# A change to a kernel

A Trainium2 kernel in raw Bass. Each change is traced through the code before it is run; then its result is given, and at the end why.

## The inputs

The reference program's inputs, by name, type and shape:

~~~text
x: float32 [6250, 64]
src: int32 [206250]
dst: int32 [206250]
edge_attr_64: float32 [206250, 64]
L0_gnn_u: float32 [16, 32]
L0_gnn_W1: float32 [128, 128]
L0_gnn_b1: float32 [128]
L0_gnn_W2: float32 [128, 128]
L0_gnn_b2: float32 [128]
L0_gnn_Wa: float32 [128, 224]
L0_gnn_ba: float32 [128]
L0_gnn_Wb: float32 [64, 128]
L0_gnn_bb: float32 [64]
~~~

## The kernel

This version passes the check below. Parts that the changes do not touch are left out, as marked.

~~~python
import concourse.bass as bass
from concourse import mybir
from contextlib import ExitStack
N, E, D, H, DU = 6250, 206250, 64, 128, 32
P = 128
TILE = 128
TPG = 4
GE = TILE * TPG
RING = 8
NG = -(-E // GE)
NT = NG * TPG
PAIRS = -(-NG // 2)
WIN = 64
GPP = 4
RB = -(-N // (P * 2)) * 2
NROWS = P * RB
RU = -(-N // P)
NKEPT = P * RU
RCH = 4
NCH = -(-RB // RCH)
PIECES = [(0, 4), (4, 8), (8, NCH)]
C = H + 1
SCRAP = N
GRING, GLEAD = 4, 3
NACC = 2
ZLEAD = 4
OLAG = 8
NSETS = 4
ZQ = 5
ZEARLY, ZFIRST = 4, 9
ZAFTER = (1, 2, 2, 2, 1, 1, 1, 1)
EPS = 1e-5
assert ZFIRST + sum(ZAFTER) == ZQ * NSETS and NG <= P * GPP and N + P < NROWS and N + WIN <= NROWS
def chunk_rows(c0, c1):
    return RCH * c0, min(RCH * c1, RB)
def kept_rows(c0, c1):
    return RCH * c0, min(RCH * c1, RU)
FIRST_SORTED, LAST_SORTED = 3, 402
NBIN = RU
LO = P
BA = 7
CAP = 4
OVER = 60
PLACES = NBIN * CAP
HEAD = P - OVER
PW = 2 * P
W = C + 1
SIZES = [32] * 4 + [16] * 4 + [8]
QLAG, VPRE, VREAD, VBC, VMASK, VSUM, VLAG = 6, 3, 7, 6, 7, 8, 5
NS = sum(SIZES) * TPG
PACK = 16
NPACK = NS // PACK
WIDE = PACK * BA
ROUNDS = [[(0, 4), (4, 5)]] + [[(a, a + 4), (a + 4, a + 8)] for a in range(5, 45, 8)] + [[(45, 49), (49, 50)]]
PARTS = [part for parts in ROUNDS for part in parts]
EARLY = 3
DIGITS_AT = (0, PACK * ROUNDS[EARLY][0][0], NS)
OVER_ROWS = len(PARTS) * (PACK // TPG)
HOT_DVE = 4
MAGIC = 12582912.0
PAIR = 2
UNITS = -(-NBIN // PAIR)
UNIT_RING = 3
LATE, LATE_LAG, STEADY = 2, 5, 3
def is_sorted(g):
    return FIRST_SORTED <= g < LAST_SORTED and g % 2 == 1
def is_plain(g):
    return 0 <= g < NG and not is_sorted(g)
PLAIN = [g for g in range(NG) if is_plain(g)]
BINNED = [g for g in range(NG) if is_sorted(g)]
PLAIN_NO = {g: n for n, g in enumerate(PLAIN)}
BINNED_NO = {g: n for n, g in enumerate(BINNED)}
NH = len(BINNED)
NV = NH // 2
BLOCKS = [BINNED[sum(SIZES[:k]):sum(SIZES[:k + 1])] for k in range(len(SIZES))]
FOLD = [max(SIZES) // len(block) for block in BLOCKS]
def src_row(g):
    return g // GPP * GPP + 2 * (g % 2) + g // 2 % 2
def row_pairs():
    pairs = {}
    for g in PLAIN:
        pairs.setdefault(src_row(g) // 2, []).append(g)
    return list(pairs.values())
ROW_PAIRS = row_pairs()
ROW_PAIR_AT = {pair[0]: m for m, pair in enumerate(ROW_PAIRS)}
ROW_PAIR_OF = {g: m for m, pair in enumerate(ROW_PAIRS) for g in pair}
def closes(g):
    return is_sorted(g) and BINNED_NO[g] % 2 == 1
def scatter_table():
    table, used, n = {}, [0] * NSETS, 0
    for s in range(NG + VLAG):
        if closes(s - VLAG):
            k = n % NSETS
            table[s - VLAG, 0] = k, used[k]
            used[k] += 1
            n += 1
        if is_plain(s):
            for t in range(TPG):
                k = n % NSETS
                table[s, t] = k, used[k]
                used[k] += 1
                n += 1
    return table, used
SCATTER, SCATTERS = scatter_table()
def unit_steps():
    at = {}
    late = len(BLOCKS) - LATE
    firsts = [block[-1] + (VREAD + 2 if k < late else LATE_LAG) for k, block in enumerate(BLOCKS)]
    for k in range(STEADY):
        for q in range(UNITS):
            span = firsts[k + 1] - firsts[k]
            at.setdefault(firsts[k] + 2 * (span * q // (2 * UNITS)), []).append((k, q))
    due = 4 * firsts[STEADY]
    for k in range(STEADY, len(BLOCKS)):
        due = max(due, 4 * firsts[k])
        for q in range(UNITS):
            at.setdefault(due // 4, []).append((k, q))
            due += 8 // FOLD[k]
    return at
UNITS_AT = unit_steps()
STEPS = max(max(UNITS_AT) + 2, NG + VSUM + 1)
CONSTS = 16
DERIVED = 6
MASKED = 7
TOP = 190 << 23
XBB_STEP = 200
UNIT_NO = {kq: n for n, kq in enumerate(kq for s in sorted(UNITS_AT) for kq in UNITS_AT[s])}
UNIT_OF = {n: kq for kq, n in UNIT_NO.items()}
APART = NG + 2
ALONE = sum(len(units) for s, units in UNITS_AT.items() if s < APART)
def load_steps():
    at = {}
    for s, units in sorted(UNITS_AT.items()):
        for k, q in units:
            at.setdefault(s + (1 if k >= len(BLOCKS) - LATE else 0), []).append((k, q))
    return at
LOADS_AT = load_steps()
QUARTERS = UNIT_RING * TPG
def ring_table():
    place, freed, arrived, at = {}, {}, {}, 0
# ... lines 141 to 151 left out
        at = (at + size) % QUARTERS
    return place, freed, arrived
def units_until(s):
    return sum(len(u) for at, u in UNITS_AT.items() if at <= s)
def unit_bins(q):
    return PAIR * q, min(PAIR, NBIN - PAIR * q)
UNIT_AT, UNIT_FREED, UNIT_ARRIVED = ring_table()
assert LO * NBIN == NKEPT >= N and OVER + PLACES == PW and 2 * OVER <= P and NH == 2 * NV and NG + max(VSUM, VLAG) < STEPS and NH == sum(SIZES)
assert NBIN == BA * BA and PACK * BA <= P and NS == NPACK * PACK and PARTS[-1][1] == NPACK and (FIRST_SORTED - 1) * TPG + 2 * NS <= NT and all(len(units) == 1 for s, units in UNITS_AT.items() if s < APART)
def build(nc, x, src_cols, dst_cols, src_rows, dst_rows, ea, u, w1t, b1, w2t, b2, wat, ba, wbt, bb, out):
    f32, bf16, i32, u16, u8 = mybir.dt.float32, mybir.dt.bfloat16, mybir.dt.int32, mybir.dt.uint16, mybir.dt.uint8
    ALU = mybir.AluOpType
    ACT = mybir.ActivationFunctionType
    AX = mybir.AxisListType
    ds = bass.ds
    table = nc.dram_tensor("p_table", (NROWS, H), f32, kind="Internal").ap()
    sums = [nc.dram_tensor(f"sums{k}", (NROWS, C), f32, kind="Internal").ap() for k in range(NSETS)]
    rows_src = nc.dram_tensor("rows_src", (P * GPP, GE), u16, kind="Internal").ap()
    rows_dst = nc.dram_tensor("rows_dst", (P, GPP * GE), u8, kind="Internal").ap()
    slots = nc.dram_tensor("slots", (NH, PLACES, TPG * W), f32, kind="Internal").ap()
    ctx = ExitStack()
    with ctx:
        def sb(name, shape, dt):
            return ctx.enter_context(nc.sbuf_tensor(name, shape, dt))
        def sem(name):
            return ctx.enter_context(nc.semaphore(name))
# ... lines 178 to 181 left out
        gS = h_flat[:, 0:2 * GE].rearrange("p (s t e) -> p s t e", s=2, t=TPG)
        gT = h_flat[:, 2 * GE:2 * GE + GE // 2].rearrange("p (t e) -> p t e", t=TPG)
        gB = h_flat[:, 3 * GE:3 * GE + GE // 2].bitcast(u16)
        hT = sb("hT", [P, NCH, RCH // 2, P], f32)
        RW = GPP * GE
        KC = RCH * C
        o1 = RING * GE
        o2 = o1 + 4 * TPG * W
        o3 = o2 + GRING * TPG * H
        SQ = RB * D
        regA = sb("regA", [P, max(2 * RW + SQ, o3, 2 * NACC * NSETS * KC)], f32)
        src_ri = regA[:, 0:RW].bitcast(i32).rearrange("p (b e) -> p b e", e=GE)
        dst_ri = regA[:, RW:2 * RW].bitcast(i32).rearrange("p (b e) -> p b e", e=GE)
        sq = regA[:, 2 * RW:2 * RW + SQ].rearrange("p (r f) -> p r f", f=D)
        far = regA[:, 2 * RW:2 * RW + RW // 2].bitcast(bf16)
        R = regA[:, 0:o1].rearrange("p (q e) -> p q e", q=RING)
        scat = regA[:, o1:o2].rearrange("p (s t c) -> p s t c", s=4, c=W)
        X = regA[:, o2:o3].rearrange("p (s t f) -> p s t f", s=GRING, f=H)
        SA = regA[:, 0:2 * NACC * NSETS * KC].rearrange("p (s k c) -> p s k c", s=NACC, k=NSETS)
        regB = sb("regB", [P, max(RB * H, NBIN * C)], f32)
        p_sb = regB[:, 0:RB * H].rearrange("p (r f) -> p r f", f=H)
        acc = regB[:, 0:NBIN * C].rearrange("p (b c) -> p b c", c=C)
        WC = 4 * GE + 2 * TPG * PW + 4 * TPG * W + UNIT_RING * PAIR * TPG * W + 2 * PAIR * TPG * LO
        regC = sb("regC", [P, WC], f32)
        def parts():
            at = [0]
            def take(width):
                at[0] += width
                assert at[0] <= WC
                return regC[:, at[0] - width:at[0]]
            return take
# ... lines 213 to 219 left out
        S = take(4 * GE).rearrange("p (s t e) -> p s t e", s=4, t=TPG)
        perm = take(2 * TPG * PW).rearrange("p (s t c) -> p s t c", s=2, t=TPG)
        slot_sb = take(4 * TPG * W).rearrange("p (s h t c) -> p s h t c", s=2, h=2, t=TPG)
        BR = take(UNIT_RING * PAIR * TPG * W).rearrange("p (s b t c) -> p s b t c", s=UNIT_RING, b=PAIR, t=TPG)
        oh2 = take(2 * PAIR * TPG * LO).rearrange("p (s b t c) -> p s b t c", s=2, b=PAIR, t=TPG)
        BRq = BR.rearrange("p s b t c -> p (s b t c)").rearrange("p (n x) -> p n x", n=QUARTERS)
        def loaded(m):
            k, at = UNIT_OF[m][0], UNIT_AT[m]
            size = TPG // FOLD[k]
            flat = BRq[:, at:at + size, :].rearrange("p n x -> p (n x)")
            return flat.rearrange("p (b t c) -> p b t c", b=PAIR, t=size)
# ... lines 231 to 240 left out
        srcF = sb("srcF", [P, NT], f32)
        dst8 = sb("dst8", [P, GPP, GE], u8)
        dB = dstR[:, :, :].rearrange("p b e -> p (b e)").bitcast(u8).rearrange("p (s b e) -> p s b e", s=2, b=GPP)
        sB = src16[:, :, :].rearrange("p (s i) e -> p s i e", s=2)
        toscrap = sb("toscrap", [P, NT], f32)
        base = sb("base", [1, P * GPP], i32)
        L = sb("L", [P, RING, H], f32)
# ... lines 248 to 250 left out
        weight25 = sb("weight25", [P, 1], f32)
        extra = sb("extra", [P, 2, TPG], f32)
        idx = sb("idx", [P, RING, TPG], i32)
        gidx = sb("gidx", [P, GRING, TPG], i32)
        A = sb("A", [P, 2, TPG, NBIN], bf16)
        rank = sb("rank", [P, 2, TPG], f32)
        over = sb("over", [P, 2, 2 * TPG - 1], bf16)
# ... lines 258 to 260 left out
        V = sb("V", [P, 2, W], f32)
# ... lines 262 to 278 left out
        zeros = sb("zeros", [P, NROWS // P // ZQ * C], f32)
        ident = sb("ident", [P, P], f32)
# ... lines 281 to 304 left out
        mode = sb("mode", [1, 1], i32)
        rc = sb("rc", [P, 2, 2, RCH], f32)
        bank = ctx.enter_context(nc.psum_tensor("bank", [P, 8, 512], f32))
# ... lines 308 to 311 left out
        def psUnit(m):
            return bank[:, 1 if m < ALONE else 2 + (m - ALONE) % 4, 0:PAIR * C]
        def psL1(s):
            return bank[:, 2 + s, :]
        def psL2(s):
            return bank[:, 4 + s, :]
        psSum = bank[:, 6:8, 0:2 * W]
        def psSlot(t):
            return bank[:, 6 + t % 2, 0:2 * W].rearrange("p (h c) -> p h c", h=2)
        psSlots = bank[:, 6:8, 0:2 * W].rearrange("p t (h c) -> p t h c", h=2)
        def psZ(c):
            return bank[:, (2, 3, 6, 7)[c % 4], :]
# ... lines 324 to 339 left out
        act_step = sem("act_step")
# ... lines 341 to 354 left out
        rows_stored = sem("rows_stored")
# ... lines 356 to 363 left out
        biasz_ready = sem("biasz_ready")
        ea_in = [sem(f"ea_in{q}") for q in range(4)]
        win_in = [sem(f"win_in{q}") for q in range(RING)]
        dB_in = [sem(f"dB_in{q}") for q in range(2)]
        sB_in = [sem(f"sB_in{q}") for q in range(2)]
# ... lines 369 to 372 left out
        mask_ready = sem("mask_ready")
        extra_ready = sem("extra_ready")
        idx_ready = sem("idx_ready")
# ... lines 376 to 381 left out
        scat_ready = sem("scat_ready")
        added = [sem(f"added{k}") for k in range(NSETS)]
        gidx_ready = sem("gidx_ready")
        gathered = [sem(f"gathered{s}") for s in range(GRING)]
        acc_in = [sem(f"acc_in{s}") for s in range(NACC)]
        acc_second = sem("acc_second")
# ... lines 388 to 435 left out
        block = ctx.enter_context(nc.Block())
        def wait(eng, s, value):
            if value > 0:
                eng.wait_ge(s, value)
        def landed(eng, g, t):
            if (g, t) in SCATTER:
                k, n = SCATTER[g, t]
                eng.wait_ge(added[k], 16 * (n + 1))
        def summed(eng, g):
            if is_plain(g):
                eng.wait_ge(sum_done, PLAIN_NO[g] + 1)
            elif is_sorted(g):
                eng.wait_ge(slot_done, TPG * (BINNED_NO[g] + 1))
        @block.sync
        def _(sp):
            x_v = x[0:NKEPT, :].rearrange("(p r) f -> p r f", p=P)
            table_v = table[0:NKEPT, :].rearrange("(p r) f -> p r f", p=P)
            def zero(k):
                q = k % ZQ
                sp.dma_start(sums[k // ZQ][q * NROWS // ZQ:(q + 1) * NROWS // ZQ, :].rearrange("(p b) c -> p (b c)", p=P), zeros[:, :]).then_inc(set_zeroed[k // ZQ], 16)
            def store_p(n):
                c0, c1 = PIECES[n]
                r0, r1 = kept_rows(c0, c1)
                sp.wait_ge(p_ready, c1)
                sp.dma_start(table_v[:, r0:r1, :], p_sb[:, r0:r1, :]).then_inc(table_stored, 16)
# ... lines 461 to 468 left out
            for k in range(ZEARLY):
                zero(k)
            sp.dma_start(L[0:D, :, :], w1t[D:2 * D, :].unsqueeze(1).broadcast_to([D, RING, H])).then_inc(w2_in, 16)
            sp.dma_start(w2[:, :], w2t).then_inc(w2_in, 16)
            with nc.allow_non_contiguous_dma("first dst of each group"):
# ... lines 474 to 478 left out
            sp.dma_start(wb[:, :], wbt).then_inc(wz_in, 16)
            sp.dma_start(bbb[:, :], bb.partition_broadcast(P)).then_inc(wz_in, 16)
            for k in range(ZEARLY, ZFIRST):
                zero(k)
            store_p(0)
            sp.wait_ge(dst8_ready, 1)
            sp.dma_start(rows_dst, dst8[:, :, :].rearrange("p b e -> p (b e)")).then_inc(rows_stored, 16)
            store_p(1)
            sp.wait_ge(src16_ready, 1)
            sp.dma_start(rows_src.rearrange("(p b) e -> p b e", b=GPP), src16[:, :, :]).then_inc(rows_stored, 16)
            store_p(2)
            sp.wait_ge(base_in, 16)
            sp.wait_ge(w2_in, 32)
            for s in range(STEPS):
                if s < NG:
                    if s % 2 == 0:
                        wait(sp, l1_done, s - RING + 2)
                        sp.dma_start(R[0:D, s % RING:s % RING + 2, :], ea[s // 2].rearrange("f (q e) -> f q e", q=2)).then_inc(ea_in[(s // 2) % 4], 16)
                    if s == 0:
                        sp.wait_ge(act_step, 1)
                        sp.wait_ge(rows_stored, 32)
                    if s % GPP == 0:
                        i = s // GPP
                        wait(sp, oh_ready, sum(1 for g in range(GPP * (i - 1)) if not is_sorted(g)))
                        wait(sp, oh_act_ready, sum(1 for g in range(GPP * (i - 1)) if is_sorted(g)))
                        sp.dma_start(dB[D:P, i % 2, :, :].rearrange("p b e -> p (b e)"), rows_dst[i].partition_broadcast(P - D)).then_inc(dB_in[i % 2], 16)
                    wait(sp, l1_done, s - RING + 1)
                    if s == 0:
                        sp.wait_ge(table_stored, 16 * len(PIECES))
                        sp.wait_ge(ends_zeroed, 32)
                    row = sp.value_load(base[0:1, s:s + 1], min_val=0, max_val=N - 1)
                    sp.dma_start(L[D:P, s % RING, :], table[ds(row, WIN), :]).then_inc(win_in[s % RING], 16)
                    if s in ROW_PAIR_AT:
                        m = ROW_PAIR_AT[s]
                        if m >= 2:
                            sp.wait_ge(mask_ready, PLAIN_NO[ROW_PAIRS[m - 2][-1]] + 1)
                        r = src_row(s) // 2 * 2
                        sp.dma_start(sB[:, m % 2, :, :].rearrange("p i e -> p (i e)"), rows_src[r:r + 2, :].rearrange("(a i) e -> a (i e)", a=1).broadcast_to([P, 2 * GE])).then_inc(sB_in[m % 2], 16)
                    if s < len(ZAFTER):
                        for k in range(sum(ZAFTER[:s]), sum(ZAFTER[:s + 1])):
                            zero(ZFIRST + k)
                if is_sorted(s - QLAG):
                    n = BINNED_NO[s - QLAG]
                    sp.wait_ge(slot_ready, 2 * (n + 1))
# ... lines 523 to 536 left out
                    h0, n = BINNED_NO[block[0]], len(block)
                    folded = slots.rearrange("n p (f x) -> n (p f) x", f=FOLD[k])
                    rows = CAP * FOLD[k]
                    for i in range(nb):
                        sp.dma_start(loaded(m)[0:rows * n, i, :, :].rearrange("p t c -> p (t c)"),
                                     folded[h0:h0 + n, rows * (b + i):rows * (b + i + 1), :]).then_inc(unit_in[UNIT_AT[m]], 16)
            for k in range(NSETS):
                sp.wait_ge(added[k], 16 * SCATTERS[k])
            sums_v = [sums[k][0:NKEPT, :].rearrange("(p r) c -> p (r c)", p=P) for k in range(NSETS)]
            out_v = out[0:NKEPT, :].rearrange("(p r) f -> p r f", p=P)
            for c in range(NCH + OLAG):
                if 2 <= c < NCH and c % 2 == 0:
                    wait(sp, s2_done, c - 2)
                    r0, r1 = kept_rows(c, min(c + 2, NCH))
                    for k in range(NSETS):
                        sp.dma_start(SA[:, c // 2 % NACC, k, 0:(r1 - r0) * C], sums_v[k][:, r0 * C:r1 * C]).then_inc(acc_in[c // 2 % NACC], 16)
                if c < 2:
                    r0, r1 = kept_rows(c, c + 1)
                    for k in range(NSETS // 2):
                        sp.dma_start(SA[:, 0, k, c * KC:(c + 1) * KC], sums_v[k][:, r0 * C:r1 * C]).then_inc((acc_in[0], acc_second)[c], 16)
                if c >= OLAG:
                    n = c - OLAG
                    sp.wait_ge(o_ready, n + 1)
                    r0, r1 = kept_rows(n, n + 1)
                    sp.dma_start(out_v[:, r0:r1, :], o_sb[:, r0:r1, :]).then_inc(stored, 16)
            sp.wait_ge(stored, 16 * NCH)
        @block.gpsimd
        def _(pool):
            nc.gpsimd.memset(w1x[:, :, :], 0.0).then_inc(w_zeroed, 1)
            nc.gpsimd.memset(wax[:, :, :], 0.0).then_inc(w_zeroed, 1)
            nc.gpsimd.memset(ident[:, :], 0.0).then_inc(consts, 1)
            nc.gpsimd.memset(tri[:, :], 1.0).then_inc(consts, 1)
            nc.gpsimd.memset(onesf[:, :], 1.0).then_inc(consts, 1)
            nc.gpsimd.memset(onesb[:, :], 1.0).then_inc(consts, 1)
            nc.gpsimd.memset(h2[:, :, :, H:W], 1.0).then_inc(consts, 1)
            nc.gpsimd.iota(winrow[:, :], [[0, 1]], base=-D, channel_multiplier=1, allow_small_or_imprecise_dtypes=True).then_inc(consts, 1)
            nc.gpsimd.iota(scrapc[:, :], [[0, 1]], base=SCRAP, channel_multiplier=1, allow_small_or_imprecise_dtypes=True).then_inc(consts, 1)
            nc.gpsimd.memset(prefix[:, :], 1.0).then_inc(consts, 1)
            nc.gpsimd.memset(same[:, :, :, :], 0.0).then_inc(consts, 1)
            nc.gpsimd.memset(gpad[:, 0:OVER_ROWS - PACK // TPG], 0.0).then_inc(consts, 1)
            nc.gpsimd.memset(gpad[:, OVER_ROWS:], 0.0).then_inc(consts, 1)
            nc.gpsimd.iota(bins[:, :], [[1, NBIN]], base=0, channel_multiplier=0, allow_small_or_imprecise_dtypes=True).then_inc(consts, 1)
            nc.gpsimd.iota(ranks[:, :], [[1, CAP]], base=64, channel_multiplier=0, allow_small_or_imprecise_dtypes=True).then_inc(consts, 1)
            nc.gpsimd.iota(overs[:, :], [[1, OVER]], base=64, channel_multiplier=0, allow_small_or_imprecise_dtypes=True).then_inc(consts, 1)
            nc.gpsimd.iota(lows[:, :, :], [[1, PAIR], [NBIN, LO]], base=0, channel_multiplier=0, allow_small_or_imprecise_dtypes=True).then_inc(consts, 1)
# ... lines 582 to 600 left out
            G = nc.gpsimd
            bstep = [0]
            def whole(ins):
                bstep[0] += 1
                ins.then_inc(bin_step, 1)
                pool.wait_ge(bin_step, bstep[0])
# ... lines 607 to 636 left out
            def gather(n):
                s = n % GRING
                wait(pool, gathered[s], 16 * TPG * (n // GRING))
                wait(pool, l1_done, n - GRING + 1)
                nc.gpsimd.dma_start(gidx[:, s, :], dst_cols[:, TPG * n:TPG * (n + 1)]).then_inc(gidx_ready, 16)
                pool.wait_ge(gidx_ready, 16 * (n + 1))
                for t in range(TPG):
                    nc.gpsimd.indirect_dma_start(out=X[:, s, t, :], out_offset=None, in_=table,
                                                 in_offset=bass.IndirectOffsetOnAxis(ap=gidx[:, s, t:t + 1], axis=0), bounds_check=last_row).then_inc(gathered[s], 16)
            def general_masks(g, steps=[0]):
                n = BINNED_NO[g]
                def linked(ins):
                    steps[0] += 1
                    ins.then_inc(gstep, 1)
                    pool.wait_ge(gstep, steps[0])
# ... lines 652 to 667 left out
            def scatter_all(g):
                n = BINNED_NO[g]
                pool.wait_ge(slot_ready, 2 * (n + 1))
                if g - 1 >= 0:
                    for k in range(NSETS):
                        before = sum(1 for (q, t), (kk, _) in SCATTER.items() if kk == k and (q < g if is_plain(q) else q + VLAG <= g))
                        wait(pool, added[k], 16 * before)
                for t in range(TPG):
                    nc.gpsimd.indirect_dma_start(out=sums[0], out_offset=bass.IndirectOffsetOnAxis(ap=gsc[:, n % 2, t:t + 1], axis=0),
                                                 in_=slot_sb[:, n % 2, 1, t, 0:C], in_offset=None, bounds_check=bound,
                                                 compute_op=ALU.add).then_inc(gadded, 16)
                    pool.wait_ge(gadded, 16 * (TPG * n + t + 1))
            def zeroed_before(g, t):
                k, n = SCATTER[g, t]
                if n == 0:
                    pool.wait_ge(set_zeroed[k], 16 * ZQ)
# ... lines 684 to 724 left out
        def _(act):
# ... lines 726 to 737 left out
            def square(n):
                r0, r1 = chunk_rows(*PIECES[n])
                act.wait_ge(ln_centred, n + 1)
                nc.scalar.activation(sq[:, r0:r1, :], h_sb[:, r0:r1, :], ACT.Square).then_inc(ln_squared, 1)
            def root(n):
                r0, r1 = chunk_rows(*PIECES[n])
                act.wait_ge(ln_var, n + 1)
                nc.scalar.activation(stat[:, 2, r0:r1], stat[:, 1, r0:r1], ACT.Sqrt, bias=epsc[:, :], scale=1.0 / D).then_inc(ln_std, 1)
            def evac_hT(c):
                r0, r1 = chunk_rows(c, c + 1)
                q = (r1 - r0) // 2
                act.wait_ge(hT_psum, c + 1)
                nc.scalar.activation(hT[:, c, 0:q, :], bank[:, c % 2, 0:q * P].rearrange("p (q e) -> p q e", e=P), ACT.Copy).then_inc(hT_ready, 1)
            def evac_p(c):
                r0, r1 = chunk_rows(c, c + 1)
                act.wait_ge(p_psum, c + 1)
                nc.scalar.activation(p_sb[:, r0:r1, :], bank[:, 2 + c % 2, 0:(r1 - r0) * H].rearrange("p (r f) -> p r f", f=H), ACT.Copy).then_inc(p_ready, 1)
# ... lines 755 to 778 left out
            def evac_slots(g, pair):
                n, t = BINNED_NO[g], 2 * pair
                act.wait_ge(slot_done, TPG * n + t + 2)
                if pair == 0:
                    wait(act, slot_out[n % 2], 32 * (n // 2))
                    wait(act, vpre_ready, n - 1)
                nc.scalar.activation(slot_sb[:, n % 2, :, t:t + 2, :].rearrange("p h t c -> p t h c"), psSlots, ACT.Copy).then_inc(slot_ready, 1)
            def seed(g):
                if g >= 2:
                    act.wait_ge(h2_ready, g - 1)
                nc.scalar.activation(psL2(g % 2).rearrange("p (t f) -> p t f", t=TPG), b2b[:, :].unsqueeze(1).broadcast_to([P, TPG, H]), ACT.Copy).then_inc(seeded, 1)
# ... lines 790 to 793 left out
            for s in range(STEPS):
# ... lines 795 to 820 left out
                if is_sorted(g):
                    n, i = BINNED_NO[g], g // GPP
                    if n == 0:
                        act.wait_ge(oh_bias_ready, 1)
                    act.wait_ge(dB_in[i % 2], 16 * (i // 2 + 1))
                    wait(act, l1_done, g - RING + 1)
                    nc.scalar.activation(R[D:P, g % RING, :], dB[D:P, i % 2, g % GPP, :], ACT.Abs, bias=oh_bias[D:P, :]).then_inc(oh_far, 1)
                if 1 <= s and s + 1 < NG:
                    seed(s + 1)
                if is_sorted(g):
                    act.wait_ge(oh_far, n + 1)
                    nc.scalar.activation(R[D:P, g % RING, :], R[D:P, g % RING, :], ACT.Relu, bias=1.0, scale=-1.0).then_inc(oh_act_ready, 1)
                if closes(s - VSUM):
                    j = BINNED_NO[s - VSUM] // 2
                    act.wait_ge(vsum_done, j + 1)
                    if j >= 4:
                        landed(act, BINNED[2 * (j - 4) + 1], 0)
                    nc.scalar.activation(vscat[:, j % 4, :], psVsum, ACT.Copy).then_inc(vscat_ready, 1)
            for k in range(NSETS):
                act.wait_ge(added[k], 16 * SCATTERS[k])
            for c in range(2):
                r0, r1 = kept_rows(c, c + 1)
                for k in range(NSETS // 2, NSETS):
                    act.dma_start(SA[:, 0, k, c * KC:(c + 1) * KC], sums[k][0:NKEPT, :].rearrange("(p r) c -> p (r c)", p=P)[:, r0 * C:r1 * C]).then_inc((acc_in[0], acc_second)[c], 16)
            for c in range(NCH + 2):
                if c < NCH:
                    r0, r1 = kept_rows(c, c + 1)
                    act.wait_ge(rc_ready, c + 1)
                    wait(act, aggT_psum, c - 1)
                    for r in range(r1 - r0):
                        made = nc.scalar.activation(agg[:, c % 2, r, :], s2[:, c % 2, r * C:r * C + H], ACT.Copy, scale=rc[:, c % 2, 1, r:r + 1])
                    made.then_inc(agg_ready, 1)
                    act.wait_ge(aggT_psum, c + 1)
                    if c >= 2:
# ... lines 855 to 866 left out
        def _(dve):
            VE = nc.vector
            count = [0]
            def link(ins):
                count[0] += 1
                ins.then_inc(dve_step, 1)
                dve.wait_ge(dve_step, count[0])
# ... lines 874 to 882 left out
            def marked(ins):
                count[0] += 1
                ins.then_inc(dve_step, 1)
                return count[0]
            def mean(n):
                r0, r1 = chunk_rows(*PIECES[n])
                dve.wait_ge(x_in[n], 16)
                dve.wait_ge(zeroed, 4)
                link(VE.tensor_reduce(stat[:, 0, r0:r1], x_sb[:, r0:r1, :], axis=AX.X, op=ALU.add))
                return marked(VE.tensor_scalar(stat[:, 3, r0:r1], stat[:, 0, r0:r1], 1.0 / D, None, ALU.mult))
            def centre(n, mean_at):
                r0, r1 = chunk_rows(*PIECES[n])
                dve.wait_ge(dve_step, mean_at)
                VE.tensor_tensor(h_sb[:, r0:r1, :], x_sb[:, r0:r1, :], stat[:, 3, r0:r1].unsqueeze(2).broadcast_to([P, r1 - r0, D]), ALU.subtract).then_inc(ln_centred, 1)
            def spread(n):
                r0, r1 = chunk_rows(*PIECES[n])
                dve.wait_ge(ln_squared, n + 1)
                VE.tensor_reduce(stat[:, 1, r0:r1], sq[:, r0:r1, :], axis=AX.X, op=ALU.add).then_inc(ln_var, 1)
            def scale(n):
                r0, r1 = chunk_rows(*PIECES[n])
                dve.wait_ge(ln_std, n + 1)
                link(VE.reciprocal(stat[:, 4, r0:r1], stat[:, 2, r0:r1]))
                VE.scalar_tensor_tensor(out=h_sb[:, r0:r1, :], in0=h_sb[:, r0:r1, :], scalar=0.0, in1=stat[:, 4, r0:r1].unsqueeze(2).broadcast_to([P, r1 - r0, D]),
                                       op0=ALU.max, op1=ALU.mult).then_inc(h_ready, 1)
# ... lines 907 to 919 left out
            def one_hot(digit, of, c, n):
                a0, a1 = DIGITS_AT[n], DIGITS_AT[n + 1]
                VE.tensor_scalar(digit[:, a0 // PACK:a1 // PACK, c, :], of[:, a0:a1].rearrange("p (n a) -> p n a", a=PACK), float(c), None, ALU.is_equal).then_inc(hot_ready[n], 1)
# ... lines 923 to 958 left out
            VE.scalar_tensor_tensor(out=over4[:, 1, :], in0=over4[:, 0, :], scalar=TPG * PLACES + OVER - 0.5, in1=over4[:, 0, :],
                                    op0=ALU.is_gt, op1=ALU.mult, accum_out=full[:, 0:1]).then_inc(full_ready, 1)
            dve.wait_ge(viol_sum, 1)
            link(VE.tensor_scalar(viol[:, 2:3], bank[:, 2, 0:1], 0.0, None, ALU.is_gt))
            VE.tensor_copy(mode[0:1, 0:1], viol[0:1, 2:3]).then_inc(mode_ready, 1)
            link(VE.scalar_tensor_tensor(out=oh_row[:, :], in0=viol[:, 2:3], scalar=-1e6, in1=winrow[:, :], op0=ALU.mult, op1=ALU.add))
            VE.tensor_scalar(oh_bias[:, :], oh_row[:, :], -1.0, None, ALU.mult).then_inc(oh_bias_ready, 1)
            dve.wait_ge(srcF_ready, 1)
            dve.wait_ge(toscrap_ready, 1)
            def sB_of(g):
                return sB[:, ROW_PAIR_OF[g] % 2, src_row(g) % 2, :]
            def flags_before(k):
                row = over[:, k, 0:TPG].copy()
                return bass.AP(row.tensor, row.offset, [list(row.ap[0]), [1, TPG], [1, TPG - 1]])
            def add_unit(k, q):
                m = UNIT_NO[k, q]
                b, nb = unit_bins(q)
                summed_bins = psUnit(m)[:, 0:nb * C].rearrange("p (b c) -> p b c", c=C)
                dve.wait_ge(unit_done, m + 1)
                if k == 0:
                    VE.tensor_copy(acc[:, b:b + nb, :], summed_bins).then_inc(acc_ready, 1)
                else:
                    dve.wait_ge(acc_ready, UNIT_NO[k - 1, q] + 1)
                    VE.tensor_tensor(acc[:, b:b + nb, :], acc[:, b:b + nb, :], summed_bins, ALU.add).then_inc(acc_ready, 1)
            for s in range(-3, STEPS + 1):
                if is_sorted(s):
                    n = BINNED_NO[s]
                    dve.wait_ge(over_done, n + 1)
                    VE.tensor_tensor(perm[:, n % 2, :, 0:OVER], psOver.unsqueeze(2).broadcast_to([P, TPG, OVER]),
                                     overs[:, :].unsqueeze(1).broadcast_to([P, TPG, OVER]), ALU.is_equal).then_inc(overslot_ready, 1)
                g = s + 1
                if 0 <= g < NG and not is_sorted(g):
                    i = g // GPP
                    dve.wait_ge(dB_in[i % 2], 16 * (i // 2 + 1))
                    wait(dve, l1_done, g - RING + 1)
                    VE.tensor_scalar(R[D:P, g % RING, :], dB[D:P, i % 2, g % GPP, :], oh_row[D:P, :], None, ALU.is_equal).then_inc(oh_ready, 1)
                if is_sorted(g):
                    n = BINNED_NO[g]
# ... lines 997 to 999 left out
                    dve.wait_ge(rank_done, n + 1)
                    VE.tensor_reduce(rank[:, n % 2, :], ranked, axis=AX.X, op=ALU.max).then_inc(rank_ready, 1)
                    wait(dve, slot_done, TPG * (n - 1))
                    VE.tensor_tensor(perm[:, n % 2, :, OVER:PW].rearrange("p t (b j) -> p t b j", j=CAP), ranked.unsqueeze(3).broadcast_to([P, TPG, NBIN, CAP]),
                                     ranks[:, :].unsqueeze(1).unsqueeze(1).broadcast_to([P, TPG, NBIN, CAP]), ALU.is_equal).then_inc(perm_ready, 1)
                    dve.wait_ge(rank_ready, n + 1)
                    wait(dve, over_done, n - 1)
                    VE.tensor_scalar(over[:, n % 2, TPG - 1:2 * TPG - 1], rank[:, n % 2, :], 64.0 + CAP - 0.5, None, ALU.is_gt).then_inc(over_ready, 1)
                    dve.wait_ge(over_ready, n + 1)
                    with nc.allow_low_precision("whole numbers up to 3"):
                        VE.tensor_reduce(earlier[:, n % 2, :], flags_before(n % 2), axis=AX.X, op=ALU.add).then_inc(earlier_ready, 1)
                if closes(s - VMASK):
                    j = BINNED_NO[s - VMASK] // 2
# ... lines 1013 to 1016 left out
                    VE.scalar_tensor_tensor(out=vS[:, j % 2, :], in0=psVrow, scalar=V[:, j % 2, C:W], in1=tri[:, :],
                                            op0=ALU.is_equal, op1=ALU.mult, accum_out=vcnt[:, j % 2:j % 2 + 1]).then_inc(vmask_ready, 1)
                if is_sorted(s + 3):
                    n = BINNED_NO[s + 3]
                    wait(dve, rank_done, n - 1)
                    VE.tensor_tensor(A[:, n % 2, :, :], binF[:, TPG * n:TPG * (n + 1)].unsqueeze(2).broadcast_to([P, TPG, NBIN]),
                                     bins[:, :].unsqueeze(1).broadcast_to([P, TPG, NBIN]), ALU.is_equal).then_inc(A_ready, 1)
                if is_plain(g):
                    n = PLAIN_NO[g]
                    m = ROW_PAIR_OF[g]
                    dve.wait_ge(sB_in[m % 2], 16 * (m // 2 + 1))
                    wait(dve, sum_done, n - 3)
                    VE.tensor_tensor(S[:, n % 4, :, :], sB_of(g).rearrange("p (t e) -> p t e", t=TPG), srcF[:, TPG * g:TPG * (g + 1)].unsqueeze(2).broadcast_to([P, TPG, TILE]),
                                     ALU.is_equal).then_inc(mask_ready, 1)
                if is_plain(s - 3):
                    n = PLAIN_NO[s - 3]
                    dve.wait_ge(scat_ready, n + 1)
                    VE.scalar_tensor_tensor(out=extra[:, n % 2, :], in0=scat[:, n % 4, :, C], scalar=weight25[:, :], in1=toscrap[:, TPG * (s - 3):TPG * (s - 2)],
                                            op0=ALU.is_gt, op1=ALU.mult).then_inc(extra_ready, 1)
                    dve.wait_ge(extra_ready, n + 1)
                    VE.tensor_tensor(idx[:, n % RING, :], extra[:, n % 2, :], srcF[:, TPG * (s - 3):TPG * (s - 2)], ALU.add).then_inc(idx_ready, 1)
                if closes(s - VMASK):
                    j = BINNED_NO[s - VMASK] // 2
                    dve.wait_ge(vmask_ready, j + 1)
                    VE.scalar_tensor_tensor(out=vextra[:, j % 2:j % 2 + 1], in0=vcnt[:, j % 2:j % 2 + 1], scalar=1.5, in1=scrapc[:, :],
                                            op0=ALU.is_gt, op1=ALU.mult).then_inc(vextra_ready, 1)
                    dve.wait_ge(vextra_ready, j + 1)
                    wait(dve, vscat_ready, j - 1)
                    VE.tensor_tensor(vidx[:, j % 6:j % 6 + 1], vextra[:, j % 2:j % 2 + 1], V[:, j % 2, C:W], ALU.max).then_inc(vidx_ready, 1)
                if is_sorted(s - VPRE):
                    n = BINNED_NO[s - VPRE]
# ... lines 1048 to 1054 left out
                    link(VE.tensor_tensor(vhalf[:, :, :], slot_sb[0:OVER, n % 2, 0, 0:2, :], slot_sb[0:OVER, n % 2, 0, 2:4, :], ALU.add))
                    VE.tensor_tensor(V[0:OVER, j % 2, :] if half == 0 else vpre[:, :], vhalf[:, 0, :], vhalf[:, 1, :], ALU.add).then_inc(vpre_ready, 1)
                for k, q in UNITS_AT.get(s - 1, ()):
                    add_unit(k, q)
# ... lines 1059 to 1095 left out
        def _(pe):
            T = nc.tensor
# ... lines 1098 to 1127 left out
            def count_tiles(k):
                if k == 0:
                    pe.wait_ge(hot_ready[0], 2 * BA)
                if k == EARLY:
                    pe.wait_ge(hot_ready[1], 2 * BA)
                wait(pe, spill_ready, k - 1)
                for j, (a0, a1) in enumerate(ROUNDS[k]):
                    for a in range(a0, a1):
                        last = T.matmul(bank[0:WIDE, (0, 6)[k % 2] + j, (a - a0) * WIDE:(a - a0 + 1) * WIDE], A2[:, a, :, :].rearrange("p c a -> p (c a)"),
                                        A1[:, a, :, :].rearrange("p c a -> p (c a)"), start=True, stop=True)
                last.then_inc(spill_psum, 1)
            def add_totals(k):
                if k == 0:
                    pe.wait_ge(group4_ready, 1)
                pe.wait_ge(spill_ready, k + 1)
                for j, (a0, a1) in enumerate(ROUNDS[k]):
                    at = PARTS.index((a0, a1))
                    first = OVER_ROWS - (at + 1) * (PACK // TPG)
                    last = T.matmul(bank[0:OVER_ROWS, 2, 0:(a1 - a0) * WIDE], gpad[:, first:first + OVER_ROWS], spill[0:WIDE, k % 2, j, 0:(a1 - a0) * WIDE],
                                    start=at == 0, stop=at == len(PARTS) - 1)
                last.then_inc(spill_used, 1)
# ... lines 1149 to 1153 left out
            pe.wait_ge(full_ready, 1)
            pe.wait_ge(far_ready, 1)
            T.matmul(bank[:, 2, 0:1], onesf[:, :], viol[:, 1:2], start=True, stop=False)
            T.matmul(bank[:, 2, 0:1], onesf[0:OVER_ROWS, :], full[:, :], start=False, stop=True).then_inc(viol_sum, 1)
            pe.wait_ge(wz_in, 16 * 5)
            pe.wait_ge(w2_in, 32)
            pe.wait_ge(mode_ready, 1)
            pe.wait_ge(biasz_ready, 1)
            def free_sums(g):
                if is_plain(g):
                    pe.wait_ge(scat_ready, PLAIN_NO[g] + 1)
                elif is_sorted(g):
                    pe.wait_ge(slot_ready, 2 * (BINNED_NO[g] + 1))
            def free_row(s):
                wait(pe, vmask_ready, sum(1 for g in BINNED if closes(g) and g <= s - VBC - 1))
            def bin_tile(g, t, general):
                n = BINNED_NO[g]
# ... lines 1171 to 1188 left out
            def add_up(k, q, general):
                m, rows, size = UNIT_NO[k, q], CAP * FOLD[k] * len(BLOCKS[k]), TPG // FOLD[k]
                nb = unit_bins(q)[1]
                pe.wait_ge(oh2_ready, m + 1)
                wait(pe, acc_ready, m if m < ALONE else m - 3)
                for i in range(nb):
                    for t in range(size):
                        last = T.matmul(psUnit(m)[:, i * C:(i + 1) * C], oh2[0:rows, m % 2, i, t, :] if not general else zeros[0:rows, 0:LO],
                                        loaded(m)[0:rows, i, t, 0:C], start=t == 0, stop=t == size - 1)
                last.then_inc(unit_done, 1)
# ... lines 1199 to 1275 left out
            def z_of_h(n):
                if n < NCH:
                    r0, r1 = chunk_rows(n, n + 1)
                    w, q = (r1 - r0) * P, (r1 - r0) // 2
                    for s in range(min(2, RU - r0)):
                        z_half = psZ(n)[:, 0:w].rearrange("p (q s e) -> p q s e", q=q, s=2)[:, :, s, :]
                        T.matmul(z_half, wax[:, s, :], hT[:, n, 0:q, :], start=s == 0, stop=False)
# ... lines 1283 to 1314 left out
def kernel(x, src, dst, edge_attr_64, L0_gnn_u, L0_gnn_W1, L0_gnn_b1, L0_gnn_W2, L0_gnn_b2, L0_gnn_Wa, L0_gnn_ba, L0_gnn_Wb, L0_gnn_bb):
# ... lines 1316 to 1318 left out
    def pad(a, n, fill):
        a = np.asarray(a)
        return np.concatenate([a, np.full((n - a.shape[0],) + a.shape[1:], fill, a.dtype)])
# ... lines 1322 to 1343 left out
    for name, a in arrays.items():
        args[name] = nc.dram_tensor(f"in_{name}", a.shape, mybir.dt.from_np(a.dtype), kind="ExternalInput").ap()
    out = nc.dram_tensor("out", (NROWS, D), mybir.dt.float32, kind="ExternalOutput").ap()
# ... lines 1347 to 1350 left out
~~~

## The check

Each version is built for the chip and then run in the instruction-level simulator with its race detector on. The run must end, and the outputs must be finite and agree with the reference within bounds. A version can fail by a data race, a semaphore race, a deadlock, NaN or inf, wrong values, a read of memory that it has not written, or a refusal by the build. The simulator fills memory that was never written with NaN and refuses most reads of bytes that still belong to an earlier tile.

## Change 1, to the kernel above

~~~diff
--- before.py
+++ after.py
@@ -35,7 +35,7 @@
     return RCH * c0, min(RCH * c1, RB)
 def kept_rows(c0, c1):
     return RCH * c0, min(RCH * c1, RU)
-FIRST_SORTED, LAST_SORTED = 3, 402
+FIRST_SORTED, LAST_SORTED = 3, 398
 NBIN = RU
 LO = P
 BA = 7
@@ -45,9 +45,9 @@
 HEAD = P - OVER
 PW = 2 * P
 W = C + 1
-SIZES = [32] * 4 + [16] * 4 + [8]
+SIZES = [32] * 6 + [6]
 QLAG, VPRE, VREAD, VBC, VMASK, VSUM, VLAG = 6, 3, 7, 6, 7, 8, 5
-NS = sum(SIZES) * TPG
+NS = 200 * TPG
 PACK = 16
 NPACK = NS // PACK
 WIDE = PACK * BA
@@ -61,7 +61,7 @@
 PAIR = 2
 UNITS = -(-NBIN // PAIR)
 UNIT_RING = 3
-LATE, LATE_LAG, STEADY = 2, 5, 3
+LATE, LATE_LAG = 2, 5
 def is_sorted(g):
     return FIRST_SORTED <= g < LAST_SORTED and g % 2 == 1
 def is_plain(g):
@@ -73,7 +73,7 @@
 NH = len(BINNED)
 NV = NH // 2
 BLOCKS = [BINNED[sum(SIZES[:k]):sum(SIZES[:k + 1])] for k in range(len(SIZES))]
-FOLD = [max(SIZES) // len(block) for block in BLOCKS]
+FOLD = [1] * 6 + [4]
 def src_row(g):
     return g // GPP * GPP + 2 * (g % 2) + g // 2 % 2
 def row_pairs():
@@ -102,20 +102,20 @@
                 n += 1
     return table, used
 SCATTER, SCATTERS = scatter_table()
+FIRST_OVER = [(sum(SCATTERS) + k) % NSETS for k in range(NSETS)]
 def unit_steps():
     at = {}
     late = len(BLOCKS) - LATE
     firsts = [block[-1] + (VREAD + 2 if k < late else LATE_LAG) for k, block in enumerate(BLOCKS)]
-    for k in range(STEADY):
+    for k in range(late):
         for q in range(UNITS):
             span = firsts[k + 1] - firsts[k]
             at.setdefault(firsts[k] + 2 * (span * q // (2 * UNITS)), []).append((k, q))
-    due = 4 * firsts[STEADY]
-    for k in range(STEADY, len(BLOCKS)):
-        due = max(due, 4 * firsts[k])
-        for q in range(UNITS):
-            at.setdefault(due // 4, []).append((k, q))
-            due += 8 // FOLD[k]
+    steps = list(range(firsts[late], NG + 2, 2)) + list(range(NG + 2, NG + VSUM - 1))
+    steps += [NG + VSUM - 1 + n // 2 for n in range(LATE * UNITS - len(steps))]
+    for s, kq in zip(steps, ((k, q) for k in range(late, len(BLOCKS)) for q in range(UNITS))):
+        at.setdefault(s, []).append(kq)
+        assert s >= firsts[kq[0]]
     return at
 UNITS_AT = unit_steps()
 STEPS = max(max(UNITS_AT) + 2, NG + VSUM + 1)
@@ -124,6 +124,7 @@
 MASKED = 7
 TOP = 190 << 23
 XBB_STEP = 200
+IDX_FIRST = 5
 UNIT_NO = {kq: n for n, kq in enumerate(kq for s in sorted(UNITS_AT) for kq in UNITS_AT[s])}
 UNIT_OF = {n: kq for kq, n in UNIT_NO.items()}
 APART = NG + 2
@@ -489,31 +490,42 @@
             store_p(2)
             sp.wait_ge(base_in, 16)
             sp.wait_ge(w2_in, 32)
+            def load_src_rows(s):
+                m = ROW_PAIR_AT[s]
+                if m >= 2:
+                    sp.wait_ge(mask_ready, PLAIN_NO[ROW_PAIRS[m - 2][-1]] + 1)
+                r = src_row(s) // 2 * 2
+                sp.dma_start(sB[:, m % 2, :, :].rearrange("p i e -> p (i e)"), rows_src[r:r + 2, :].rearrange("(a i) e -> a (i e)", a=1).broadcast_to([P, 2 * GE])).then_inc(sB_in[m % 2], 16)
+            def load_dst_rows(i):
+                sp.dma_start(dB[D:P, i % 2, :, :].rearrange("p b e -> p (b e)"), rows_dst[i].partition_broadcast(P - D)).then_inc(dB_in[i % 2], 16)
+            def load_ea(s):
+                sp.dma_start(R[0:D, s % RING:s % RING + 2, :], ea[s // 2].rearrange("f (q e) -> f q e", q=2)).then_inc(ea_in[(s // 2) % 4], 16)
+            load_ea(0)
+            sp.wait_ge(act_step, 1)
+            sp.wait_ge(rows_stored, 32)
+            load_dst_rows(0)
+            load_src_rows(0)
+            load_src_rows(1)
+            load_dst_rows(1)
+            load_ea(2)
             for s in range(STEPS):
                 if s < NG:
-                    if s % 2 == 0:
+                    if s % 2 == 0 and s > 2:
                         wait(sp, l1_done, s - RING + 2)
-                        sp.dma_start(R[0:D, s % RING:s % RING + 2, :], ea[s // 2].rearrange("f (q e) -> f q e", q=2)).then_inc(ea_in[(s // 2) % 4], 16)
-                    if s == 0:
-                        sp.wait_ge(act_step, 1)
-                        sp.wait_ge(rows_stored, 32)
-                    if s % GPP == 0:
+                        load_ea(s)
+                    if s % GPP == 0 and s > GPP:
                         i = s // GPP
                         wait(sp, oh_ready, sum(1 for g in range(GPP * (i - 1)) if not is_sorted(g)))
                         wait(sp, oh_act_ready, sum(1 for g in range(GPP * (i - 1)) if is_sorted(g)))
-                        sp.dma_start(dB[D:P, i % 2, :, :].rearrange("p b e -> p (b e)"), rows_dst[i].partition_broadcast(P - D)).then_inc(dB_in[i % 2], 16)
+                        load_dst_rows(i)
                     wait(sp, l1_done, s - RING + 1)
                     if s == 0:
                         sp.wait_ge(table_stored, 16 * len(PIECES))
                         sp.wait_ge(ends_zeroed, 32)
                     row = sp.value_load(base[0:1, s:s + 1], min_val=0, max_val=N - 1)
                     sp.dma_start(L[D:P, s % RING, :], table[ds(row, WIN), :]).then_inc(win_in[s % RING], 16)
-                    if s in ROW_PAIR_AT:
-                        m = ROW_PAIR_AT[s]
-                        if m >= 2:
-                            sp.wait_ge(mask_ready, PLAIN_NO[ROW_PAIRS[m - 2][-1]] + 1)
-                        r = src_row(s) // 2 * 2
-                        sp.dma_start(sB[:, m % 2, :, :].rearrange("p i e -> p (i e)"), rows_src[r:r + 2, :].rearrange("(a i) e -> a (i e)", a=1).broadcast_to([P, 2 * GE])).then_inc(sB_in[m % 2], 16)
+                    if s in ROW_PAIR_AT and s > 1:
+                        load_src_rows(s)
                     if s < len(ZAFTER):
                         for k in range(sum(ZAFTER[:s]), sum(ZAFTER[:s + 1])):
                             zero(ZFIRST + k)
@@ -540,8 +552,6 @@
                     for i in range(nb):
                         sp.dma_start(loaded(m)[0:rows * n, i, :, :].rearrange("p t c -> p (t c)"),
                                      folded[h0:h0 + n, rows * (b + i):rows * (b + i + 1), :]).then_inc(unit_in[UNIT_AT[m]], 16)
-            for k in range(NSETS):
-                sp.wait_ge(added[k], 16 * SCATTERS[k])
             sums_v = [sums[k][0:NKEPT, :].rearrange("(p r) c -> p (r c)", p=P) for k in range(NSETS)]
             out_v = out[0:NKEPT, :].rearrange("(p r) f -> p r f", p=P)
             for c in range(NCH + OLAG):
@@ -549,11 +559,15 @@
                     wait(sp, s2_done, c - 2)
                     r0, r1 = kept_rows(c, min(c + 2, NCH))
                     for k in range(NSETS):
+                        if c == 2:
+                            sp.wait_ge(added[k], 16 * SCATTERS[k])
                         sp.dma_start(SA[:, c // 2 % NACC, k, 0:(r1 - r0) * C], sums_v[k][:, r0 * C:r1 * C]).then_inc(acc_in[c // 2 % NACC], 16)
-                if c < 2:
-                    r0, r1 = kept_rows(c, c + 1)
-                    for k in range(NSETS // 2):
-                        sp.dma_start(SA[:, 0, k, c * KC:(c + 1) * KC], sums_v[k][:, r0 * C:r1 * C]).then_inc((acc_in[0], acc_second)[c], 16)
+                if c == 0:
+                    for k in FIRST_OVER[0::2]:
+                        sp.wait_ge(added[k], 16 * SCATTERS[k])
+                        for b in range(2):
+                            r0, r1 = kept_rows(b, b + 1)
+                            sp.dma_start(SA[:, 0, k, b * KC:(b + 1) * KC], sums_v[k][:, r0 * C:r1 * C]).then_inc((acc_in[0], acc_second)[b], 16)
                 if c >= OLAG:
                     n = c - OLAG
                     sp.wait_ge(o_ready, n + 1)
@@ -836,11 +850,10 @@
                     if j >= 4:
                         landed(act, BINNED[2 * (j - 4) + 1], 0)
                     nc.scalar.activation(vscat[:, j % 4, :], psVsum, ACT.Copy).then_inc(vscat_ready, 1)
-            for k in range(NSETS):
+            for k in FIRST_OVER[1::2]:
                 act.wait_ge(added[k], 16 * SCATTERS[k])
-            for c in range(2):
-                r0, r1 = kept_rows(c, c + 1)
-                for k in range(NSETS // 2, NSETS):
+                for c in range(2):
+                    r0, r1 = kept_rows(c, c + 1)
                     act.dma_start(SA[:, 0, k, c * KC:(c + 1) * KC], sums[k][0:NKEPT, :].rearrange("(p r) c -> p (r c)", p=P)[:, r0 * C:r1 * C]).then_inc((acc_in[0], acc_second)[c], 16)
             for c in range(NCH + 2):
                 if c < NCH:
@@ -980,7 +993,16 @@
                 else:
                     dve.wait_ge(acc_ready, UNIT_NO[k - 1, q] + 1)
                     VE.tensor_tensor(acc[:, b:b + nb, :], acc[:, b:b + nb, :], summed_bins, ALU.add).then_inc(acc_ready, 1)
+            def rows_of(g):
+                n = PLAIN_NO[g]
+                dve.wait_ge(scat_ready, n + 1)
+                VE.scalar_tensor_tensor(out=extra[:, n % 2, :], in0=scat[:, n % 4, :, C], scalar=weight25[:, :], in1=toscrap[:, TPG * g:TPG * (g + 1)],
+                                        op0=ALU.is_gt, op1=ALU.mult).then_inc(extra_ready, 1)
+                dve.wait_ge(extra_ready, n + 1)
+                VE.tensor_tensor(idx[:, n % RING, :], extra[:, n % 2, :], srcF[:, TPG * g:TPG * (g + 1)], ALU.add).then_inc(idx_ready, 1)
             for s in range(-3, STEPS + 1):
+                if is_plain(s - 3) and s <= IDX_FIRST:
+                    rows_of(s - 3)
                 if is_sorted(s):
                     n = BINNED_NO[s]
                     dve.wait_ge(over_done, n + 1)
@@ -1026,15 +1048,11 @@
                     m = ROW_PAIR_OF[g]
                     dve.wait_ge(sB_in[m % 2], 16 * (m // 2 + 1))
                     wait(dve, sum_done, n - 3)
-                    VE.tensor_tensor(S[:, n % 4, :, :], sB_of(g).rearrange("p (t e) -> p t e", t=TPG), srcF[:, TPG * g:TPG * (g + 1)].unsqueeze(2).broadcast_to([P, TPG, TILE]),
-                                     ALU.is_equal).then_inc(mask_ready, 1)
-                if is_plain(s - 3):
-                    n = PLAIN_NO[s - 3]
-                    dve.wait_ge(scat_ready, n + 1)
-                    VE.scalar_tensor_tensor(out=extra[:, n % 2, :], in0=scat[:, n % 4, :, C], scalar=weight25[:, :], in1=toscrap[:, TPG * (s - 3):TPG * (s - 2)],
-                                            op0=ALU.is_gt, op1=ALU.mult).then_inc(extra_ready, 1)
-                    dve.wait_ge(extra_ready, n + 1)
-                    VE.tensor_tensor(idx[:, n % RING, :], extra[:, n % 2, :], srcF[:, TPG * (s - 3):TPG * (s - 2)], ALU.add).then_inc(idx_ready, 1)
+                    for t in range(TPG):
+                        made = VE.tensor_scalar(S[:, n % 4, t, :], sB_of(g)[:, t * TILE:(t + 1) * TILE], srcF[:, TPG * g + t:TPG * g + t + 1], None, ALU.is_equal)
+                    made.then_inc(mask_ready, 1)
+                if is_plain(s - 3) and s > IDX_FIRST:
+                    rows_of(s - 3)
                 if closes(s - VMASK):
                     j = BINNED_NO[s - VMASK] // 2
                     dve.wait_ge(vmask_ready, j + 1)
@@ -1157,8 +1175,10 @@
             T.matmul(bank[:, 2, 0:1], onesf[0:OVER_ROWS, :], full[:, :], start=False, stop=True).then_inc(viol_sum, 1)
             pe.wait_ge(wz_in, 16 * 5)
             pe.wait_ge(w2_in, 32)
+            pe.wait_ge(biasz_ready, 1)
+            for k in range(3):
+                T.matmul(psL1(1), ident[:, :], zeros[:, 0:GE], start=True, stop=True)
             pe.wait_ge(mode_ready, 1)
-            pe.wait_ge(biasz_ready, 1)
             def free_sums(g):
                 if is_plain(g):
                     pe.wait_ge(scat_ready, PLAIN_NO[g] + 1)
~~~

### Trace

1. The diff, in order.
- Constants: `LAST_SORTED` 402 to 398, `SIZES`, `NS = 200 * TPG`, `FOLD`; `STEADY` is dropped.
- `FIRST_OVER` is new; `unit_steps` spreads the late blocks differently; `IDX_FIRST` is new.
- Sync: first loads into R, dB and sB (`ea_in`, `dB_in`, `sB_in`) move ahead of the loop.
- Sync and ACT tail: the wait on all four `added[k]` is split per set, around DMAs into SA (`acc_in`, `acc_second`).
- DVE: `rows_of` (extra, idx) moves earlier for s <= 5; the S mask becomes four `tensor_scalar` instructions.
- PE: three matmuls into `psL1(1)` (bank 3) before `mode_ready`.

2. Constants. NG = 403, so the sorted groups are 3, 5, ..., 397, which is 198; 6*32 + 6 = 198 = NH, and NV = 99. NS = 800 = 50*16, and 8 + 1600 = 1608 <= NT = 1612. The asserts on these hold. Groups 399 and 401 become plain, so there are 205 plain groups. The last block has rows 4*4*6 = 96, within 128 partitions, with `size` = 1.

3. Unit steps. Block ends are 65, 129, 193, 257, 321, 385 and 397, so `firsts` = 74, 138, 202, 266, 330, 390, 402. Block 0 uses 74 + 2*(64q//50), all distinct; block 4 ends at 330 + 56 = 386. The late steps are 390..404 by two (8), 405..409 (5), then two per step from 410 to 427 and one at 428. Block 6 starts at 416 >= 402. Each step below APART = 405 holds one unit. ALONE = 133 and STEPS = 430; late loads reach 429 and `add_unit` ends at s = 429. Block 5 stores its last slot row at 385 + 6 = 391 and its first load is at 391, later in that iteration. `ring_table` is partly left out; the sizes are 4 and then 1 in 12 quarters. Nothing printed breaks here.

4. Row pairs. `ROW_PAIR_AT` has keys 0, 1, 4, 8, ..., 396, 399, 400, 401. At the end m = 100 is [396, 398], 101 is [399], 102 is [400, 402], 103 is [401]. The load at 400 waits for the mask of 398, and the load at 401 for the mask of 399; both masks need only earlier loads. No cycle appears.

5. Preloads. Could `load_ea(2)` overwrite `src_ri`? It writes R slots 2 and 3, floats 1024 to 2047, still in `src_ri`. Sync has already passed `src16_ready`, and `rows_stored` 32 before it. `load_dst_rows(1)` writes the half of dstR that used to be written after `table_stored` too; `rows_stored` 32 covers the store from dst8, and `act_step` is waited for. Any other reader of dstR lies in left-out lines. Increments per semaphore are unchanged: the loop now starts at s = 4 for ea and s = 8 for dB.

6. DVE masks. Each new `tensor_scalar` reads a 128-column slice of sB and a [P, 1] f32 column of srcF and writes one t of S. The increment is on the last of four; the Trainium skill gives VectorE a strict FIFO queue, so the fourth completion covers the others. S slot reuse is behind `sum_done` n - 3. `rows_of` keeps the waits on `scat_ready` and `extra_ready`. At s = 3 to 5 it needs groups 0 to 2 evacuated, and their masks were issued at earlier s. This closes.

7. PE matmuls. ident is 128 by 128, zeros has 10*129 = 1290 columns, and 512 are used: one bank. They sit in bank 3, used by `evac_p` for odd chunks. The setup lines that order PE after that evacuation are left out, so this place stays unsettled.

8. Tail: which scatters end each set? `scatter_table` numbers 204 plain groups before 402, giving 816, plus 99 closing pairs (the last, 397, at s = 402 ahead of the plain tiles). So (402, 0) is n = 915, set 3; (402, 1) set 0; (402, 2) set 1; (402, 3) set 2. The total is 919, so `FIRST_OVER` = [3, 0, 1, 2]. Sync takes sets 3 and 1; ACT takes 0 and 2. `acc_in[0]` and `acc_second` still receive 64 each.

9. Which bytes does SA share? R is floats 0 to 4095; scat starts at o1 = 4096, with 4*130 = 520 floats per slot; X starts at 6176. SA has 1032 floats per set, so slot 0 is 0 to 4127 and slot 1 is 4128 to 8255. Group 402 has plain number 204, so its scat slot is 204 % 4 = 0, floats 4096 to 4615. Does SA[0, 3], floats 3096 to 4127, hit a pending scatter? It touches only tile 0 of that slot, 4096 to 4225, and sync has waited `added[3]`, which covers (402, 0). That early part closes.

10. The slot-1 load. At c = 2, `wait(sp, s2_done, c - 2)` has value 0 and emits nothing. For k = 0 the code does `sp.wait_ge(added[k], 16 * SCATTERS[k])` and then writes `SA[:, c // 2 % NACC, k, 0:(r1 - r0) * C]`: slot 1, set 0, 8*129 = 1032 floats, 4128 to 5159. Tile 3 of scat slot 0 is floats 4486 to 4614 of its 129 scattered columns. Scatter (402, 3) belongs to set 2. By now sync has waited `added[3]`, `added[1]` and `added[0]`, but not `added[2]`; that comes at k = 2, two DMAs later.

11. Could something else order them? ACT waits `added[2]`, but only before its own SA[0, 2] DMA, and sync does not wait on ACT there. Completion of (402, 2) does not show that the later scatter (402, 3) has read its source: the Trainium skill's DMA page says only the full completion semaphore proves a DMA done and that nothing orders DMAs across engines. Reuse guards such as `landed` cover older scat slots, as no plain group follows 402. Unit work on PE and DVE needs no completion of that scatter in any printed line. The removed loop `for k in range(NSETS): sp.wait_ge(added[k], ...)` was what ordered this write. The scatter's own source line is left out, but DVE's `scat[:, n % 4, :, C]` fixes the slot layout.

12. Forecast. The strongest fault is the sync DMA into SA slot 1, set 0, which is unordered against the last scatter's read of scat slot 0, tile 3. It holds on every schedule as a missing ordering, whatever the timing. The bank 3 matmuls are a lesser, unsettled possibility of the same kind. The geometry, unit steps and preloads show no failure, so a data race is expected.

Verdict before the run: it fails with a data race (chance of passing: 14 in 100).

### Result

The version failed with a data race.

~~~text
RaceCondition: Single-core race (core 0)
WRITE(regA) without proper synchronization with prior op READ(regA) that updates added2 to 3680, but this WRITE only waited on added2 >= 3664. Both are SDMA packets (numbered per (queue, engine) ring, over the whole run, in the order their producers registered them): prior is packets on SWDGE queue 0 (qPoolDynamic) engines 0,1,2,3,4,5,6,7,8,9,10,11,12,13,14,15 (#918 on engine 0); current is packets on HWDGE queue of SP (qSPDynamicHW) engines 0,1,2,3,4,5,6,7,8,9,10,11,12,13,14,15 (#1692 on engine 0): different DMA queues, and nothing but a waited semaphore orders packets across queues. Remedy:  [cut]
Prior Instruction I-10982 :  PL DMACopy wait:S[added2]>=3664 out=[dt.float32@sums2_set:[[129, 6400], [1, 129]]] in=[dt.float32@regA_set+4486:[[8256, 128], [1, 129]], dt.int32@idx_set+19:[[32, 128], [1, 1]], R[Pool_bound]] queue=qPoolDynamic mode=Copy oob_is_err=True cce_op=AluOpType.add single_packet=False ant_dge_precooked=False  update:S[added2]+=16
Current Instruction I-8375 :  SP DMACopy wait:S[added0]>=3680 out=[dt.float32@regA_set+4128:[[8256, 128], [1, 1032]]] in=[dt.float32@sums0_set+1032:[[6321, 128], [1, 1032]]] queue=qSPDynamicHW mode=Copy oob_is_err=True cce_op=AluOpType.bypass single_packet=False ant_dge_precooked=True  update:S[acc_in1]+=16
~~~

## Trying a fix

Step 10 found it. The prior read at `regA_set+4486` is scatter (402, 3), which raises `added2` to 3680. The SP write at `regA_set+4128`, 1032 floats, waits `added0` at 3680 but is ordered only behind `added2` at 3664. The remedy text is cut.

~~~diff
--- before.py
+++ after.py
@@ -559,7 +559,8 @@
                     wait(sp, s2_done, c - 2)
                     r0, r1 = kept_rows(c, min(c + 2, NCH))
+                    if c == 2:
+                        for k in range(NSETS):
+                            sp.wait_ge(added[k], 16 * SCATTERS[k])
                     for k in range(NSETS):
-                        if c == 2:
-                            sp.wait_ge(added[k], 16 * SCATTERS[k])
                         sp.dma_start(SA[:, c // 2 % NACC, k, 0:(r1 - r0) * C], sums_v[k][:, r0 * C:r1 * C]).then_inc(acc_in[c // 2 % NACC], 16)
                 if c == 0:
~~~

All four final counts are now awaited before any write to SA slot 1, so scat tiles in floats 4128 to 8255 are free. In slot 0 only set 3 reaches scat, in tile 0 of group 402, and sync awaits `added[3]` first. No count changes, and the scatters need nothing from these loads, so no deadlock is added. The remaining risk is a later fault in left-out tail lines, or wrong values that the race hid. Chance of passing: 88 in 100.

The patched version passed the check.

The run confirms that awaiting all four `added[k]` counts before the first slot-1 load removes the race, and the patched version passed the check in the simulator; it was not run on a chip. This cures the fault. It gives up the overlap of the slot-1 loads of sets 0 and 1 with the last scatter into set 2. The split waits for SA slot 0 remain, and no other printed place needs mending.

## Why change 1 failed

The rule is in the message and the Trainium skill's DMA page: across queues, only a waited semaphore orders transfers. In the kernel before the change, sync's loop over all four `added[k]` stood ahead of every SA load it issued and protected this write. A chip could be harmed: the scatter may read overwritten bytes and add wrong values to `sums[2]` (not run).

The trace in hindsight. Steps 8 to 11 decided it, and they hold.

Step 7 rested on left-out setup lines for bank 3. The patched version keeps those three matmuls, so that doubt is settled for the simulator only. Step 3 left `ring_table` partly open, and step 5 left other readers of dstR open; both changes also stand in the patched version.

To carry over. When one wait on several completion semaphores is split so that each guards its own DMA, compare each DMA's destination bytes with the sources and destinations of every transfer still pending, not just those of the set it loads. Here the load of set 0 could overwrite the source of a scatter into set 2 that was still pending.
